# A change to a kernel

A Trainium2 kernel in raw Bass. Each change is traced through the code before it is run; then its result is given, and at the end why.

## The inputs

The reference program's inputs, by name, type and shape:

~~~text
x: float32 [4, 256, 256]
ctx_512: float32 [4, 256, 64]
g_xattn: float32 [1]
g_ffn: float32 [1]
L0_xattn_W0: float32 [8, 64, 32]
L0_xattn_a_self0: float32 [8, 32]
L0_xattn_a_neigh0: float32 [8, 32]
L0_xattn_b0: float32 [8, 32]
L0_xattn_W1: float32 [8, 256, 32]
L0_xattn_a_self1: float32 [8, 32]
L0_xattn_a_neigh1: float32 [8, 32]
L0_xattn_b1: float32 [8, 32]
L0_ffn_Wg1: float32 [8, 256]
L0_ffn_Wg2: float32 [8, 8]
L0_ffn_Wup: float32 [8, 128, 256]
L0_ffn_bup: float32 [8, 128]
L0_ffn_Wdown: float32 [8, 256, 128]
L0_ffn_bdown: float32 [8, 256]
~~~

## The kernel

This version passes the check below. Parts that the changes do not touch are left out, as marked.

~~~python
from contextlib import ExitStack
import numpy as np
import concourse.bass as bass
from concourse import mybir
ALU = mybir.AluOpType
ACT = mybir.ActivationFunctionType
AX = mybir.AxisListType
F32 = mybir.dt.float32
F32R = mybir.dt.float32r
BF16 = mybir.dt.bfloat16
I32 = mybir.dt.int32
U32 = mybir.dt.uint32
P = 128
B, N, D = 4, 256, 256
FIN = 64
H, FO = 8, 32
E, HE = 8, 128
T = B * N
NT = T // P
C = N // P
STEPS = B * E
WARM_MMS = 10
PICK_LAG = 8
# ... lines 24 to 30 stand in the diff
EPS = 1e-5
MASK = 1e10
# ... lines 33 to 35 left out
def build(nc, x, ctx_t, w0, small, w1, bias_2, b0_r, b1_r, wup, wdown, bdown_2, check_w, avec, out):
    with ExitStack() as stack:
        def sb(name, shape, dt=F32):
            return stack.enter_context(nc.sbuf_tensor(name, shape, dt))
        def sem(name):
            return stack.enter_context(nc.semaphore(name))
        x_sb = sb("x_sb", [P, NT, D])
# ... lines 43 to 48 left out
        gates = sb("gates", [P, 2])
# ... lines 50 to 53 left out
        wdown_sb = sb("wdown_sb", [P, E, D])
# ... lines 55 to 58 left out
        wdown_hi, wdown_lo = sb("wdown_hi", [P, E, D], F32R), sb("wdown_lo", [P, E, D], F32R)
# ... lines 60 to 65 left out
        ones_r = sb("ones_r", [P, N], F32R)
        pick = sb("pick", [P, E, P], F32R)
        expert_no = sb("expert_no", [P, E])
# ... lines 69 to 78 stand in the diff
        peaks = sb("peaks", [P, P])
        peak_max = sb("peak_max", [P, 1])
# ... lines 81 to 93 left out
        mv = sb("mv", [P, NT, 2])
        veps = sb("veps", [P, NT])
        nmean = sb("nmean", [P, NT])
        rstd = sb("rstd", [P, NT])
        shift = sb("shift", [P, NT])
        xn = sb("xn", [P, NT, D])
# ... lines 100 to 137 left out
        nmax = sb("nmax", [P, C])
        psum_p = sb("psum_p", [P, C])
# ... lines 140 to 146 stand in the diff
            sem(n) for n in ("ctx_ld", "ctx2_ld", "w0_ld", "small_ld", "w1_ld", "bias_ld", "wup_ld", "wdown_ld", "bdown_ld", "check_ld"))
        warm_rdy, warm_mm = sem("warm_rdy"), sem("warm_mm")
        raw_zero, ident_bf_rdy, ident_rdy, pick_raw, pick_rdy, consts_rdy, ones_r_rdy, gates_rdy, bias_zero, bdown_zero, score_zero, ctx_ones = (
            sem(n) for n in ("raw_zero", "ident_bf_rdy", "ident_rdy", "pick_raw", "pick_rdy", "consts_rdy", "ones_r_rdy",
                             "gates_rdy", "bias_zero", "bdown_zero", "score_zero", "ctx_ones"))
        wup_hi_rdy, wup_lo_rdy = sem("wup_hi_rdy"), sem("wup_lo_rdy")
# ... lines 153 to 161 stand in the diff
        peaks_part, peaks_rdy, peaks_mm, peak_max_rdy, peak_diag_rdy, peaks_all_mm, peaks_all_rdy = (
            sem(n) for n in ("peaks_part", "peaks_rdy", "peaks_mm", "peak_max_rdy", "peak_diag_rdy", "peaks_all_mm",
                             "peaks_all_rdy"))
        check_step, xsq_rdy, flag_step, good_rdy, good_mm, flag_rdy = (
            sem(n) for n in ("check_step", "xsq_rdy", "flag_step", "good_rdy", "good_mm", "flag_rdy"))
        stat_rdy, mv_rdy, veps_rdy, rstd_rdy, shift_rdy, xn_rdy, xn2_rdy, xt_mm, xt_hi_rdy, xt_lo_rdy = (
            sem(n) for n in ("stat_rdy", "mv_rdy", "veps_rdy", "rstd_rdy", "shift_rdy", "xn_rdy", "xn2_rdy", "xt_mm",
# ... lines 169 to 172 left out
        up_mm, pick_mm, silu_rdy, hid_rdy, hid_hi_rdy, hid_lo_rdy, down_mm, first_half_mm, out_rdy, stored = (
# ... lines 174 to 188 left out
        def pair(b):
            return slice(C * b, C * b + C)
        def act_out(n):
# ... lines 192 to 199 stand in the diff
            return slice(q * EQ * HE, (q + 1) * EQ * HE), slice(q * EQ, (q + 1) * EQ)
        def on_general(eng, body):
# ... lines 202 to 209 left out
        def _(sp):
            def load_x(b):
                sp.dma_start(x_sb[:, pair(b), :], x[b].rearrange("(c p) d -> p c d", p=P)).then_inc(x_in[b], 16)
            sp.dma_start(w0_sb[:], w0).then_inc(w0_ld, 16)
            load_x(0)
            sp.dma_start(w1_sb[:], w1).then_inc(w1_ld, 16)
            load_x(1)
            sp.wait_ge(bias_zero, 1)
            sp.dma_start(bias_sb[0:33:32, :], bias_2).then_inc(bias_ld, 16)
            load_x(2)
# ... lines 220 to 229 stand in the diff
                for b in range(B - 1):
                    sp.wait_ge(out_rdy, NT * run + C * (b + 1))
                    sp.dma_start(out[b].rearrange("(c p) d -> p c d", p=P), out_sb[:, pair(b), :]).then_inc(stored, 16)
                for t in range(C):
                    sp.wait_ge(out_rdy, NT * (run + 1) - C + t + 1)
                    sp.dma_start(out[B - 1, t * P:(t + 1) * P, :], out_sb[:, NT - C + t, :]).then_inc(stored, 16)
                sp.wait_ge(stored, 16 * (B - 1 + C) * (run + 1))
# ... lines 237 to 248 left out
        def row_power(pool, run, b):
            nb = run * B + b
            pool.wait_ge(veps_rdy, 2 * nb + 2)
            nc.gpsimd.tensor_tensor(rstd[:, pair(b)], veps[:, pair(b)], powers[:, 0:C], ALU.pow).then_inc(rstd_rdy, 1)
            pool.wait_ge(rstd_rdy, nb + 1)
            nc.gpsimd.tensor_tensor(shift[:, pair(b)], nmean[:, pair(b)], rstd[:, pair(b)], ALU.mult).then_inc(shift_rdy, 1)
        def scores(pool, run, b):
            nb = run * B + b
            r = pair(b)
            done = [(run * (B - 1) + b - 1) * SCORE_STEPS]
            last = done[0] + SCORE_STEPS
            def link(ins, chained=True):
                done[0] += 1
                ins.then_inc(score_step, 1)
                if chained:
                    pool.wait_ge(score_step, done[0])
            pool.wait_ge(lidx_rdy, C * (nb + 1))
            link(nc.gpsimd.tensor_copy(lidx_f[:, r, 0:2], lidx[:, r, 0:2]))
            pool.wait_ge(lth_rdy, nb + 1)
            link(nc.gpsimd.tensor_scalar(prob[:, 0, r], lth[:, r], 0.5, 0.5, ALU.mult, ALU.add), False)
            link(nc.gpsimd.tensor_scalar(prob[:, 1, r], lth[:, r], -0.5, 0.5, ALU.mult, ALU.add))
            for k in range(2):
                for t in range(C * b, C * b + C):
                    link(nc.gpsimd.tensor_scalar(hit[:, k, t, :], expert_no[:], lidx_f[:, t, k:k + 1], prob[:, k, t:t + 1],
                                                 ALU.is_equal, ALU.mult), k == 1 and t == C * b + C - 1)
            link(nc.gpsimd.tensor_tensor(score[:, r, :], hit[:, 0, r, :], hit[:, 1, r, :], ALU.add))
            link(nc.gpsimd.tensor_copy(score_hi[:, r, :], score[:, r, :]))
            if run >= 1:
                pool.wait_ge(score_mm, run * B)
            if nb == 1:
                pool.wait_ge(score_zero, 1)
            hi, whole = (v.rearrange("p t (a e) -> p t a e", a=1).broadcast_to([P, C, 2, E])
                         for v in (score_hi[:, r, :].bitcast(F32), score[:, r, :]))
            nc.gpsimd.tensor_copy(score_parts[:, r, 0:2, 0:E], hi).then_inc(score_rdy, 1)
            nc.gpsimd.tensor_tensor(score_parts[:, r, 0:2, E:2 * E], whole, hi,
                                    ALU.subtract).then_inc(score_rdy, 1)
            assert done[0] == last
        @block.gpsimd
        def _(pool):
# ... lines 288 to 307 left out
            def rows_onehot(b):
                for t in range(C * b, C * b + C):
                    pool.wait_ge(top_rdy, t + 1)
                    nc.gpsimd.tensor_scalar(onehot[:, t, :], x_sb[:, t, :], top[:, t, 0:1], None,
                                            ALU.is_equal).then_inc(onehot2_rdy, 1)
# ... lines 313 to 349 stand in the diff
                ins.then_inc(check_step, 1)
                pool.wait_ge(check_step, done[0])
# ... lines 352 to 385 left out
            scores(pool, 0, 3)
            check_rows()
            def general():
                for b in range(B):
                    row_power(pool, 1, b)
                for b in range(1, B):
                    scores(pool, 1, b)
            on_general(pool, general)
# ... lines 394 to 402 stand in the diff
            act.wait_ge(gate_in_rdy, run * B + b + 1)
            nc.scalar.activation(gate_h[:, pair(b), :], gate_in[:, pair(b), :], ACT.Tanh).then_inc(gate_h_rdy, 1)
        def act_diff(act, run, b):
            act.wait_ge(ldiff_rdy, run * B + b + 1)
            nc.scalar.activation(lth[:, pair(b)], ldiff[:, pair(b)], ACT.Tanh, scale=0.5).then_inc(lth_rdy, 1)
        def act_silu(act, run, k):
            n = run * STEPS + k
# ... lines 410 to 416 stand in the diff
            act.wait_ge(hid_rdy, n + 1)
            if n >= HID_SLOTS:
                act.wait_ge(down_mm, n - HID_SLOTS + 1)
            nc.scalar.copy(hid_hi[:, n % HID_SLOTS, :], hid[:, n % 2, :]).then_inc(hid_hi_rdy, 1)
        def act_experts(act, run, extra):
            for i in range(STEPS + PICK_LAG):
                b, e = i // E, i % E
                if i < STEPS:
                    act_silu(act, run, i)
                    if b >= 1 and e == 2:
                        act_gate(act, run, b)
                    if b >= 1 and e == 3:
# ... lines 429 to 437 stand in the diff
                if run == 0 and 12 <= i < 12 + NT:
                    t = i - 12
                    nc.scalar.activation(out_sq(t), x_sb[:, t, :], ACT.Square, accum_out=xsq[:, t:t + 1]).then_inc(xsq_rdy, 1)
# ... lines 441 to 443 left out
        def _(act):
            act.dma_start(ctx_sb[0:FIN, 0:N], ctx_t[:, 0:N]).then_inc(ctx_ld, 16)
            act.dma_start(ctx_sb[0:FIN, N:T], ctx_t[:, N:T]).then_inc(ctx2_ld, 16)
            nc.scalar.preload_act_table(ACT.Exp)
            def bias_part():
                act.wait_ge(bias_ld, 16)
# ... lines 450 to 459 stand in the diff
            def exp0(b):
                act.wait_ge(neg0_rdy, b + 1)
                nc.scalar.activation(elu_exp[:, b, :, :], elu_exp[:, b, :, :], ACT.Exp, scale=-1.0).then_inc(exp0_rdy, 1)
            def minus1(b):
                act.wait_ge(feat1_mm, b + 1)
                nc.scalar.activation(elu_exp[:, b, :, :], both(FEAT1[b]), ACT.Relu, scale=-1.0).then_inc(neg1_rdy, 1)
            def exp1(b):
                act.wait_ge(neg1_rdy, b + 1)
                nc.scalar.activation(elu_exp[:, b, :, :], elu_exp[:, b, :, :], ACT.Exp, scale=-1.0).then_inc(exp1_rdy, 1)
            def wdown_part(q):
                _, es = quarter(q)
                act.wait_ge(wdown_ld, 16)
                nc.scalar.copy(wdown_hi[:, es, :], wdown_sb[:, es, :]).then_inc(wdown_hi_rdy, 1)
            def wup_part(q):
                cols, _ = quarter(q)
                act.wait_ge(wup_ld, 16)
                nc.scalar.copy(wup_hi[:, :, cols], wup_sb[:, :, cols]).then_inc(wup_hi_rdy, 1)
# ... lines 477 to 484 left out
            minus1(0)
            exp1(0)
            turned(1)
            minus0(3)
            exp0(3)
            act.wait_ge(small_ld, 16)
# ... lines 491 to 512 stand in the diff
                    act.wait_ge(g_vec, b * VEC_GRAPH + 1)
                    nc.scalar.activation(grstd[:], gve[:], ACT.Sqrt).then_inc(g_sqrt, 1)
                    for l in range(2):
                        act.wait_ge(g_feat_mm, b * 2 + (l + 1))
                        nc.scalar.copy(feat, bank[:, 0, :]).then_inc(g_feat, 1)
                        with act.Fori(0, H) as h:
                            turn = b * (2 * H) + h + (l * H + 1)
                            act.wait_ge(g_max, turn)
# ... lines 521 to 523 left out
                            act.wait_ge(g_alpha_mm, turn)
                            nc.scalar.copy(alpha_t, bank[:, 2, :]).then_inc(g_alpha_t, 1)
                        act.wait_ge(g_z, b * 2 + (l + 1))
                        nc.scalar.activation(gneg, gz, ACT.Relu, scale=-1.0).then_inc(g_neg, 1)
                        act.wait_ge(g_neg, b * 2 + (l + 1))
                        nc.scalar.activation(gexp, gneg, ACT.Exp, scale=-1.0).then_inc(g_zexp, 1)
# ... lines 530 to 536 stand in the diff
                act_experts(act, 1, {})
            on_general(act, general)
        def pe_xt(pe, run, b):
            nb = run * B + b
            if nb == 0:
                pe.wait_ge(ident_rdy, 1)
# ... lines 543 to 550 stand in the diff
            mm.then_inc(xt_mm, 1)
        def pe_gate(pe, run, b):
            nb = run * B + b
            if nb == 0:
                pe.wait_ge(wg1_lo_rdy, 1)
            else:
                pe.wait_ge(score_t_rdy, nb)
            pe.wait_ge(xt_lo_rdy, nb + 1)
            for t in range(C):
                dst = bank[:, ROUTE, t * 2 * E:(t + 1) * 2 * E]
                for c in range(C):
                    nc.tensor.matmul(dst, xt_hi[:, b, c, t * P:(t + 1) * P], wg1_parts[:, c, :], start=(c == 0), stop=False)
                    mm = nc.tensor.matmul(dst, xt_lo[:, b, c, t * P:(t + 1) * P], wg1_parts[:, c, :],
                                          start=False, stop=(c == C - 1))
            mm.then_inc(gate_mm, 1)
        def pe_score(pe, run, b):
            pe.wait_ge(score_rdy, 2 * (run * B + b + 1))
            for t in range(C):
                mm = nc.tensor.transpose(bank[:, ROUTE, t * P:(t + 1) * P],
# ... lines 570 to 575 left out
        def pe_peaks_spread(pe):
            pe.wait_ge(peak_diag_rdy, 1)
            nc.tensor.matmul(bank[:, ROUTE, CHECK_COL:CHECK_COL + 8], ones[:], peak_diag[:, 0:8],
                             start=True, stop=True).then_inc(peaks_all_mm, 1)
        def pe_good_count(pe):
            pe.wait_ge(good_rdy, 1)
            pe.wait_ge(score_t_rdy, B)
            nc.tensor.matmul(bank[:, ROUTE, CHECK_COL:CHECK_COL + NT], ones[:], good[:],
                             start=True, stop=True).then_inc(good_mm, 1)
        def pe_up(pe, run, k):
# ... lines 586 to 600 stand in the diff
            if e == 0:
                pe.wait_ge(xt_lo_rdy, run * B + b + 1)
            for c in range(C):
                mm = nc.tensor.matmul(dst, wup_hi[:, c, cols], xt_lo[:, b, c, :], start=False, stop=(c == C - 1))
            mm.then_inc(up_mm, 1)
        def pe_pick(pe, run, k):
# ... lines 607 to 610 left out
            if n == 0:
# ... lines 612 to 619 stand in the diff
        def pe_down(pe, run, k):
            n = run * STEPS + k
            b, e = k // E, k % E
            nb = run * B + b
            if n == 0:
                pe.wait_ge(bdown_rdy, 1)
# ... lines 626 to 632 stand in the diff
            pe.wait_ge(hid_lo_rdy, n + 1)
            if e == 0 and b == B - 1:
                pe.wait_ge(silu_rdy, (run + 1) * STEPS - 1)
            for t in range(C):
                dst = down_sums(b, t)
                part = slice(t * P, (t + 1) * P)
                if e == 0:
                    nc.tensor.matmul(dst, score_t[:, b, part], bdown_parts[:], start=(t == 0 or b == B - 1), stop=False,
# ... lines 641 to 643 left out
                mm = nc.tensor.matmul(dst, hid_lo[:, n % HID_SLOTS, part], wdown_hi[:, e, :], start=False,
# ... lines 645 to 648 left out
        def pe_experts(pe, run, extra):
            for i in range(STEPS + DOWN_LAG):
                b, e = i // E, i % E
                if i < STEPS:
                    pe_up(pe, run, i)
                if PICK_LAG <= i < STEPS + PICK_LAG:
                    pe_pick(pe, run, i - PICK_LAG)
                for step in extra.get(i, ()):
                    step()
                if e == 0 and 1 <= b < B:
# ... lines 659 to 665 stand in the diff
                        pe.wait_ge(peaks_all_rdy, 1)
                    pe_score(pe, run, b)
                if run == 0 and i == 2 * E + 2:
                    pe_peaks_turn(pe)
                if run == 0 and i == 2 * E + 4:
                    pe_peaks_spread(pe)
                if run == 0 and i == STEPS + 5:
                    pe_good_count(pe)
        @block.tensor
        def _(pe):
# ... lines 676 to 682 stand in the diff
                else:
# ... lines 684 to 704 stand in the diff
                if b == 0:
# ... lines 706 to 710 left out
                for c in range(C):
                    mm = nc.tensor.matmul(both(FEAT0[b])[:, c, :], w0_sb[:, c * P:(c + 1) * P], ctx_sb[:, b * N:(b + 1) * N],
                                          start=True, stop=True)
                mm.then_inc(feat0_mm, 1)
            def feat1(b, t):
# ... lines 716 to 723 stand in the diff
                if (b, t) == (0, 0):
                    pe.wait_ge(ones_r_rdy, 1)
                    pe.wait_ge(bias_rdy, 1)
                mm = nc.tensor.matmul(dst, ones_r[:, 0:P], bias_parts[:], start=False, stop=True)
                if t == C - 1:
                    mm.then_inc(feat1_mm, 1)
# ... lines 730 to 737 stand in the diff
                    pe.wait_ge(source_rdy, b)
# ... lines 739 to 748 stand in the diff
            for _ in range(WARM_MMS):
                mm = nc.tensor.matmul(bank[:, FEAT1[1], 0:N], warm_in[:, 0:P], warm_in[:], start=True, stop=True)
            mm.then_inc(warm_mm, 1)
# ... lines 752 to 754 left out
            turn(0)
            feat1(0, 0)
            feat1(0, 1)
            twice_part(0)
            feat0(3)
            turn(1)
            feat1(1, 0)
# ... lines 762 to 779 stand in the diff
                        if l == 0:
# ... lines 781 to 783 left out
                        for j in range(C):
                            dst = bank[:, 0, j * D:(j + 1) * D]
                            if l == 0:
                                mm = nc.tensor.matmul(dst, ctxt_b[:, j * P:(j + 1) * P], w0_sb[0:FIN, :], start=True, stop=True)
                            else:
                                for c in range(C):
                                    mm = nc.tensor.matmul(dst, gh_t[:, c, j * P:(j + 1) * P], w1_sb[:, c, :],
                                                          start=(c == 0), stop=(c == C - 1))
                        mm.then_inc(g_feat_mm, 1)
                        with pe.Fori(0, H) as h:
                            turn = b * (2 * H) + h + (l * H + 1)
                            pe.wait_ge(g_diag, turn)
                            for j in range(C):
                                mm = nc.tensor.matmul(bank[:, 1, j * P:(j + 1) * P], ones[:], diag[:, j, :],
# ... lines 798 to 800 left out
                            for i in range(C):
                                for j in range(C):
                                    mm = nc.tensor.transpose(bank[:, 2, j * N + i * P:j * N + (i + 1) * P],
# ... lines 804 to 806 left out
                            for i in range(C):
                                for j in range(C):
                                    mm = nc.tensor.matmul(bank[:, 3, bass.ds(h * FO + i * D, FO)],
# ... lines 810 to 813 left out
                        if l == 0:
                            pe.wait_ge(g_h, b * 2 + 1)
                            for i in range(C):
                                for c in range(C):
                                    mm = nc.tensor.transpose(bank[:, 4, c * N + i * P:c * N + (i + 1) * P],
# ... lines 819 to 824 left out
        def dve_stats(dve, run, b):
            for t in range(C * b, C * b + C):
                if run == 0:
                    dve.wait_ge(xa_rdy, t + 1)
                nc.vector.bn_stats(stat[:, t, :], xa[:, t, :]).then_inc(stat_rdy, 1)
            for t in range(C * b, C * b + C):
                dve.wait_ge(stat_rdy, NT * run + t + 1)
                nc.vector.bn_aggr(mv[:, t, :], stat[:, t, :]).then_inc(mv_rdy, 1)
            dve.wait_ge(mv_rdy, C * (run * B + b + 1))
            nc.vector.tensor_scalar(veps[:, pair(b)], mv[:, pair(b), 1], EPS, None, ALU.add).then_inc(veps_rdy, 1)
# ... lines 835 to 842 stand in the diff
        def dve_gate_sum(dve, run, b):
            dve.wait_ge(gate_mm, run * B + b + 1)
            nc.vector.tensor_reduce(gate_in[:, pair(b), :],
                                    bank[:, ROUTE, 0:C * 2 * E].rearrange("p (t k e) -> p t e k", t=C, k=2),
                                    AX.X, ALU.add).then_inc(gate_in_rdy, 1)
        def dve_logits(dve, run, b):
            nb = run * B + b
            r = pair(b)
# ... lines 851 to 930 left out
        def dve_experts(dve, run, extra):
            for i in range(STEPS + PICK_LAG + 1):
                b, e = i // E, i % E
                if PICK_LAG <= i < STEPS + PICK_LAG:
                    dve_weigh(dve, run, i - PICK_LAG)
                if i > PICK_LAG:
                    dve_weigh_lo(dve, run, i - PICK_LAG - 1)
                if e == 1 and 1 <= b < B:
                    dve_gate_sum(dve, run, b)
                if e == 2 and 1 <= b < B:
                    dve_logits(dve, run, b)
                for step in extra.get(i, ()):
# ... lines 943 to 949 stand in the diff
            dve_finish(dve, run, B - 1)
        @block.vector
        def _(dve):
# ... lines 953 to 959 left out
            def rows_top(b):
                dve.wait_ge(x_in[b], 16)
                for t in range(C * b, C * b + C):
                    nc.vector.max(top[:, t, :], x_sb[:, t, :]).then_inc(top_rdy, 1)
            def rows_onehot(b):
                for t in range(C * b, C * b + C):
# ... lines 966 to 974 stand in the diff
                                               in1=both(FEAT0[b]), op0=ALU.add, op1=ALU.max).then_inc(h1_rdy, 1)
            def elu1(b):
                dve.wait_ge(exp1_rdy, b + 1)
                nc.vector.scalar_tensor_tensor(out=elu_exp[:, b, :, :], in0=elu_exp[:, b, :, :], scalar=-1.0,
                                               in1=both(FEAT1[b]), op0=ALU.add, op1=ALU.max).then_inc(z_rdy, 1)
            def gated(b):
# ... lines 981 to 989 stand in the diff
                    nc.vector.scalar_tensor_tensor(out=xa[:, C * b + t, :], in0=bank[:, GATHER[b][t], t * D:(t + 1) * D],
                                                   scalar=gates[:, 0:1], in1=x_sb[:, C * b + t, :],
                                                   op0=ALU.mult, op1=ALU.add).then_inc(xa_rdy, 1)
            rows_top(0)
            rows_onehot(0)
            dve.wait_ge(bias_hi_rdy, 1)
            nc.vector.tensor_tensor(bias_parts[32:33, :], bias_sb[32:33, :], bias_parts[32:33, :].bitcast(F32),
                                    ALU.subtract).then_inc(bias_rdy, 1)
            elu0(0)
            rows_top(1)
            elu0(1)
# ... lines 1001 to 1013 stand in the diff
            dve.wait_ge(wg1_hi_rdy, 1)
            nc.vector.tensor_tensor(wg1_parts[:, :, E:2 * E], wg1_sb, wg1_parts[:, :, 0:E].bitcast(F32),
# ... lines 1016 to 1029 stand in the diff
                dve.wait_ge(check_ld, 32)
                dve.wait_ge(peaks_part, 1)
                nc.vector.tensor_reduce(peaks[0:FIN, 0:1], ctx_sb[0:FIN, :], AX.X, ALU.max, apply_absolute_value=True).then_inc(peaks_part, 1)
                nc.vector.tensor_reduce(colsum[:, 0:2], w0t, AX.X, ALU.add, apply_absolute_value=True).then_inc(peaks_part, 1)
                nc.vector.tensor_reduce(colsum[:, 2:4], w1t, AX.X, ALU.add, apply_absolute_value=True).then_inc(peaks_part, 1)
                nc.vector.tensor_reduce(peaks[0:H, 3:7], a_sb[:], AX.X, ALU.add, apply_absolute_value=True).then_inc(peaks_part, 1)
# ... lines 1036 to 1045 left out
            def check_peaks_all():
                dve.wait_ge(peaks_all_mm, 1)
                nc.vector.tensor_copy(peaks_all[:], bank[:, ROUTE, CHECK_COL:CHECK_COL + 8]).then_inc(peaks_all_rdy, 1)
            def check_flag():
                dve.wait_ge(good_mm, 1)
                nc.vector.tensor_reduce(flag_f[:], bank[:, ROUTE, CHECK_COL:CHECK_COL + NT], AX.X, ALU.min).then_inc(flag_step, 1)
                dve.wait_ge(flag_step, 1)
# ... lines 1053 to 1060 stand in the diff
                for t in range(NT):
                    nc.vector.bn_stats(xstat[:, t, :], x_sb[:, t, :]).then_inc(g_stat, 1)
# ... lines 1063 to 1066 left out
                with dve.Fori(0, B) as b:
# ... lines 1068 to 1074 left out
                    for c in range(C):
                        rows = x_sb[:, bass.ds(b * C + c, 1), :].rearrange("p a n -> p (a n)")
# ... lines 1077 to 1173 left out
    args.append(nc.dram_tensor(_OUT[0], _OUT[1], F32, kind="ExternalOutput").ap())
# ... lines 1175 to 1180 left out
~~~

## The check

Each version is built for the chip and then run in the instruction-level simulator with its race detector on. The run must end, and the outputs must be finite and agree with the reference within bounds. A version can fail by a data race, a semaphore race, a deadlock, NaN or inf, wrong values, a read of memory that it has not written, or a refusal by the build. The simulator fills memory that was never written with NaN and refuses most reads of bytes that still belong to an earlier tile.

## Change 1, to the kernel above

~~~diff
--- before.py
+++ after.py
@@ -24,7 +24,11 @@
 DOWN_LAG = PICK_LAG + 3
 SILU_SLOTS = PICK_LAG + 2
 HID_SLOTS = 4
-SCORE_PLACE = (3, 6, 6, 6)
+SCORE_PLACE = (5, 6, 6, 6)
+NORM_PLACE = (3, 2, 2, None)
+XT_PLACE = (6, 4, 4, None)
+XT_LOW_PLACE = (6, 5, 5, None)
+FIRST_PICKED = 2
 WQ = 4
 EQ = E // WQ
 KS = 32 + 2 * E
@@ -69,10 +73,14 @@
         warm_in = sb("warm_in", [P, N], F32R)
         powers = sb("powers", [P, 2 * NT])
         top = sb("top", [P, NT, 8])
-        onehot = sb("onehot", [P, NT, N], BF16)
-        onehot_t = sb("onehot_t", [P, B, C, N], BF16)
-        source = sb("source", [P, C, N])
-        source_next = sb("source_next", [P, B - 1, C, N])
+        onehot = sb("onehot", [P, C * FIRST_PICKED, N], BF16)
+        onehot_t = sb("onehot_t", [P, FIRST_PICKED, C, N], BF16)
+        source = sb("source", [P, FIRST_PICKED, C, N])
+        leader = sb("leader", [P, NT, 8], U32)
+        leader2 = sb("leader2", [P, NT, 8], U32)
+        rows = sb("rows", [P, B, C, N])
+        leader_hbm = {b: nc.dram_tensor(f"leader_hbm{b}", [N, 8], U32) for b in range(FIRST_PICKED, B)}
+        z_hbm = {b: nc.dram_tensor(f"z_hbm{b}", [N, D], F32) for b in range(FIRST_PICKED, B)}
         elu_exp = sb("elu_exp", [P, B, C, N])
         h1 = sb("h1", [P, B, C, N])
         xa = sb("xa", [P, NT, D])
@@ -140,7 +148,7 @@
         rsum = sb("rsum", [P, C])
         bank = stack.enter_context(nc.psum_tensor("bank", [P, 8, 512], F32))
         CHECK_COL = C * P
-        TURN, TWICE, FEAT0, FEAT1, GATHER = (2, 2, 2, 7), (0, 0, 6, 7), (6, 7, 4, 6), (1, 3, 1, 3), ((4, 5), (1, 1), (6, 6), (7, 7))
+        TURN, TWICE, FEAT0, FEAT1, GATHER = 2, 0, (6, 7, 4, 6), (1, 3, 7, 6), ((4, 5), (1, 1))
         XT, ROUTE, UP, PICK, DOWN = 0, 2, (4, 5), (1, 3), (6, 7)
         x_in = [sem(f"x_in{b}") for b in range(B)]
         ctx_ld, ctx2_ld, w0_ld, small_ld, w1_ld, bias_ld, wup_ld, wdown_ld, bdown_ld, check_ld = (
@@ -153,9 +161,11 @@
         wdown_hi_rdy, wdown_lo_rdy, bdown_hi_rdy, bdown_rdy, wg1_hi_rdy, wg1_lo_rdy, bias_hi_rdy, bias_rdy = (
             sem(n) for n in ("wdown_hi_rdy", "wdown_lo_rdy", "bdown_hi_rdy", "bdown_rdy", "wg1_hi_rdy", "wg1_lo_rdy",
                              "bias_hi_rdy", "bias_rdy"))
-        top_rdy, onehot_rdy, onehot2_rdy, turn_mm, onehot_t_rdy, onehot_t2_rdy, twice_mm, source0_rdy, source_rdy = (
-            sem(n) for n in ("top_rdy", "onehot_rdy", "onehot2_rdy", "turn_mm", "onehot_t_rdy", "onehot_t2_rdy", "twice_mm",
-                             "source0_rdy", "source_rdy"))
+        top_rdy, onehot_rdy, onehot2_rdy, turn_mm, onehot_t_rdy, twice_mm, source0_rdy, source_rdy, leader_rdy = (
+            sem(n) for n in ("top_rdy", "onehot_rdy", "onehot2_rdy", "turn_mm", "onehot_t_rdy", "twice_mm",
+                             "source0_rdy", "source_rdy", "leader_rdy"))
+        leader_st, leader2_ld, z_st, rows_ld = ({b: sem(f"{n}{b}") for b in range(FIRST_PICKED, B)}
+                                                for n in ("leader_st", "leader2_ld", "z_st", "rows_ld"))
         feat0_mm, neg0_rdy, exp0_rdy, h1_rdy = (sem(n) for n in ("feat0_mm", "neg0_rdy", "exp0_rdy", "h1_rdy"))
         feat1_mm, neg1_rdy, exp1_rdy, z_rdy, gather_mm, xa_rdy = (
             sem(n) for n in ("feat1_mm", "neg1_rdy", "exp1_rdy", "z_rdy", "gather_mm", "xa_rdy"))
@@ -192,8 +202,10 @@
             return act_sb[:, n % SILU_SLOTS, :]
         def down_sums(b, t):
             return bank[:, UP[0], 0:D] if (b, t) == (B - 1, 1) else bank[:, DOWN[b % 2], t * D:(t + 1) * D]
-        def turned_bank(b):
-            return bank[:, TURN[b], 0:N].bitcast(BF16).rearrange("p (c n) -> p c n", c=C)
+        def turned_bank():
+            return bank[:, TURN, 0:N].bitcast(BF16).rearrange("p (c n) -> p c n", c=C)
+        def up_bank(n):
+            return PICK[1] if n == 2 else UP[n % 2]
         def both(k):
             return bank[:, k, :].rearrange("p (c n) -> p c n", c=C)
         def quarter(q):
@@ -220,10 +232,20 @@
             sp.dma_start(small_sb[:], small).then_inc(small_ld, 16)
             load_x(3)
             sp.dma_start(wup_sb[:], wup).then_inc(wup_ld, 16)
-            sp.dma_start(wdown_sb[:], wdown).then_inc(wdown_ld, 16)
             sp.wait_ge(bdown_zero, 1)
             sp.dma_start(bdown_sb[0:2 * E, :], bdown_2).then_inc(bdown_ld, 16)
             sp.dma_start(bdown_sb[32:KS, :], bdown_2).then_inc(bdown_ld, 16)
+            def leader_out(b):
+                sp.wait_ge(leader_rdy, C * (b + 1 - FIRST_PICKED))
+                sp.dma_start(leader_hbm[b][:].rearrange("(c p) k -> p c k", p=P), leader[:, pair(b), :]).then_inc(leader_st[b], 16)
+            def z_out(b):
+                sp.wait_ge(z_rdy, b + 1)
+                sp.dma_start(z_hbm[b][:].rearrange("(c p) d -> p c d", p=P), elu_exp[:, b, :, :]).then_inc(z_st[b], 16)
+            leader_out(2)
+            sp.dma_start(wdown_sb[:], wdown).then_inc(wdown_ld, 16)
+            leader_out(3)
+            z_out(2)
+            z_out(3)
             sp.dma_start(check_sb[:], check_w).then_inc(check_ld, 16)
             sp.dma_start(a_sb[:], avec.rearrange("k h o -> h k o")).then_inc(check_ld, 16)
             def store(run):
@@ -313,37 +335,41 @@
             pool.wait_ge(pick_raw, 2)
             nc.gpsimd.tensor_copy(pick[:], pick_f).then_inc(pick_rdy, 1)
             rows_onehot(1)
-            rows_onehot(2)
             def wup_part(q):
                 cols, _ = quarter(q)
                 pool.wait_ge(wup_hi_rdy, q + 1)
                 nc.gpsimd.tensor_tensor(wup_lo[:, :, cols], wup_sb[:, :, cols], wup_hi[:, :, cols].bitcast(F32),
                                         ALU.subtract).then_inc(wup_lo_rdy, 1)
-            def wdown_part(q):
-                _, es = quarter(q)
-                pool.wait_ge(wdown_hi_rdy, q + 1)
-                nc.gpsimd.tensor_tensor(wdown_lo[:, es, :], wdown_sb[:, es, :], wdown_hi[:, es, :].bitcast(F32),
-                                        ALU.subtract).then_inc(wdown_lo_rdy, 1)
-            wup_part(0)
-            row_power(pool, 0, 0)
-            rows_onehot(3)
-            wup_part(1)
-            wup_part(2)
-            row_power(pool, 0, 1)
-            wup_part(3)
-            wdown_part(0)
-            wdown_part(1)
-            row_power(pool, 0, 2)
+            def leaders(b):
+                pool.wait_ge(leader_st[b], 16)
+                for t in range(C * b, C * b + C):
+                    nc.gpsimd.indirect_dma_start(leader2[:, t, :], None, leader_hbm[b][:],
+                                                 bass.IndirectOffsetOnAxis(leader[:, t, 0:1], 0)).then_inc(leader2_ld[b], 16)
+            def fetch(b):
+                pool.wait_ge(leader2_ld[b], 16 * C)
+                pool.wait_ge(z_st[b], 16)
+                for t in range(C):
+                    nc.gpsimd.indirect_dma_start(rows[:, b, t, :], None, z_hbm[b][:],
+                                                 bass.IndirectOffsetOnAxis(leader2[:, C * b + t, 0:1], 0)).then_inc(rows_ld[b], 16)
             pool.wait_ge(bdown_ld, 32)
             nc.gpsimd.tensor_copy(bdown_parts[:], bdown_sb[:]).then_inc(bdown_hi_rdy, 1)
             pool.wait_ge(bdown_hi_rdy, 1)
             nc.gpsimd.tensor_tensor(bdown_parts[32:KS, :], bdown_sb[32:KS, :], bdown_parts[32:KS, :].bitcast(F32),
                                     ALU.subtract).then_inc(bdown_rdy, 1)
             pool.wait_ge(bdown_rdy, 1)
-            wdown_part(2)
-            wdown_part(3)
+            wup_part(0)
+            wup_part(1)
+            row_power(pool, 0, 0)
+            leaders(2)
+            wup_part(2)
+            wup_part(3)
+            leaders(3)
+            row_power(pool, 0, 1)
+            fetch(2)
+            fetch(3)
+            row_power(pool, 0, 2)
+            scores(pool, 0, 1)
             row_power(pool, 0, 3)
-            scores(pool, 0, 1)
             done = [0]
             def link(ins):
                 done[0] += 1
@@ -394,9 +420,9 @@
         def act_xt(act, run, b):
             act.wait_ge(xt_mm, run * B + b + 1)
             nc.scalar.copy(xt_hi[:, b, :, :], both(XT)).then_inc(xt_hi_rdy, 1)
-        def act_norm(act, run, b, tiles):
+        def act_norm(act, run, b):
             act.wait_ge(shift_rdy, run * B + b + 1)
-            for t in tiles:
+            for t in range(C):
                 nc.scalar.activation(xn[:, C * b + t, :], xa[:, C * b + t, :], ACT.Identity, bias=shift[:, C * b + t:C * b + t + 1],
                                      scale=rstd[:, C * b + t:C * b + t + 1]).then_inc(xn2_rdy, 1)
         def act_gate(act, run, b):
@@ -410,7 +436,7 @@
             act.wait_ge(up_mm, n + 1)
             if n >= SILU_SLOTS:
                 act.wait_ge(hid_rdy, n - SILU_SLOTS + 1)
-            nc.scalar.activation(act_out(n), bank[:, UP[n % 2], 0:N], ACT.Silu,
+            nc.scalar.activation(act_out(n), bank[:, up_bank(n), 0:N], ACT.Silu,
                                  bias=bup_sb[:, k % E:k % E + 1]).then_inc(silu_rdy, 1)
         def act_hid(act, run, k):
             n = run * STEPS + k
@@ -429,9 +455,9 @@
                         act_diff(act, run, b)
                 if i >= PICK_LAG:
                     act_hid(act, run, i - PICK_LAG)
-                if e == 2 and b + 1 < B:
-                    act_norm(act, run, b + 1, range(C))
-                if e == 4 and b + 1 < B:
+                if b + 1 < B and e == NORM_PLACE[b]:
+                    act_norm(act, run, b + 1)
+                if b + 1 < B and e == XT_PLACE[b]:
                     act_xt(act, run, b + 1)
                 for step in extra.get(i, ()):
                     step()
@@ -450,10 +476,10 @@
                 nc.scalar.copy(bias_parts[:], bias_sb[:]).then_inc(bias_hi_rdy, 1)
             def turned(b):
                 act.wait_ge(turn_mm, b + 1)
-                nc.scalar.copy(onehot_t[:, b, :, :], turned_bank(b)).then_inc(onehot_t_rdy, 1)
+                nc.scalar.copy(onehot_t[:, b, :, :], turned_bank()).then_inc(onehot_t_rdy, 1)
             def source_copy(b):
                 act.wait_ge(twice_mm, b + 1)
-                nc.scalar.copy(source_next[:, b - 1, :, :], both(TWICE[b])).then_inc(source_rdy, 1)
+                nc.scalar.copy(source[:, b, :, :], both(TWICE)).then_inc(source_rdy, 1)
             def minus0(b):
                 act.wait_ge(feat0_mm, b + 1)
                 nc.scalar.activation(elu_exp[:, b, :, :], both(FEAT0[b]), ACT.Relu, scale=-1.0).then_inc(neg0_rdy, 1)
@@ -491,22 +517,20 @@
             nc.scalar.activation(gates[:], small_sb[:, PK_GATE:PK_BUP], ACT.Tanh).then_inc(gates_rdy, 1)
             wup_part(0)
             wup_part(1)
+            wup_part(2)
+            wup_part(3)
             source_copy(1)
             minus1(1)
-            act_norm(act, 0, 0, (1,))
             exp1(1)
-            source_copy(2)
+            minus1(2)
             act_xt(act, 0, 0)
-            wup_part(2)
-            minus1(2)
             exp1(2)
+            minus1(3)
             act_gate(act, 0, 0)
-            minus1(3)
-            act_diff(act, 0, 0)
             exp1(3)
             nc.scalar.preload_act_table(ACT.Silu)
-            wup_part(3)
-            act_experts(act, 0, {0: [lambda: source_copy(3)], 1: [lambda: wdown_part(0)],
+            act_diff(act, 0, 0)
+            act_experts(act, 0, {1: [lambda: wdown_part(0)],
                                  3: [lambda: wdown_part(1)], 5: [lambda: wdown_part(2)], 7: [lambda: wdown_part(3)]})
             def general():
                 with act.Fori(0, B) as b:
@@ -530,7 +554,6 @@
                         if l == 0:
                             act.wait_ge(g_h_mm, b + 1)
                             nc.scalar.copy(gh_t, bank[:, 4, :]).then_inc(g_h_t, 1)
-                act_norm(act, 1, 0, (1,))
                 act_xt(act, 1, 0)
                 act_gate(act, 1, 0)
                 act_diff(act, 1, 0)
@@ -543,8 +566,10 @@
                 pe.wait_ge(source_rdy, 1)
             else:
                 pe.wait_ge(xt_lo_rdy, nb)
-            pe.wait_ge(xn_rdy, run + 1)
-            pe.wait_ge(xn2_rdy, run * (NT - 1) + C * (b + 1) - 1)
+            if b == 0:
+                pe.wait_ge(xn_rdy, C * (run + 1))
+            else:
+                pe.wait_ge(xn2_rdy, run * (NT - C) + C * b)
             for c in range(C):
                 for t in range(C):
                     mm = nc.tensor.transpose(both(XT)[:, c, t * P:(t + 1) * P], xn[:, C * b + t, c * P:(c + 1) * P], ident[:])
@@ -586,15 +611,19 @@
             n = run * STEPS + k
             b, e = k // E, k % E
             cols = slice(e * HE, (e + 1) * HE)
-            if n >= 2:
+            if n < 2:
+                pe.wait_ge(xa_rdy, n + 1)
+            elif n == 2:
+                pe.wait_ge(z_rdy, 2)
+            elif n == 4:
+                pe.wait_ge(silu_rdy, 1)
+            else:
                 pe.wait_ge(silu_rdy, n - 1)
-            else:
-                pe.wait_ge(xa_rdy, n + 1)
             if n < E and n % EQ == 0:
                 pe.wait_ge(wup_lo_rdy, n // EQ + 1)
             if e == 0:
                 pe.wait_ge(xt_hi_rdy, run * B + b + 1)
-            dst = bank[:, UP[n % 2], 0:N]
+            dst = bank[:, up_bank(n), 0:N]
             for c in range(C):
                 nc.tensor.matmul(dst, wup_hi[:, c, cols], xt_hi[:, b, c, :], start=(c == 0), stop=False)
                 nc.tensor.matmul(dst, wup_lo[:, c, cols], xt_hi[:, b, c, :], start=False, stop=False)
@@ -612,8 +641,6 @@
                 pe.wait_ge(pick_rdy, 1)
             if n == 0:
                 pe.wait_ge(xa_rdy, 2 * C)
-            if n == 1:
-                pe.wait_ge(z_rdy, B)
             if n >= 2:
                 pe.wait_ge(hid_rdy, n - 1)
             nc.tensor.matmul(bank[:, PICK[n % 2], 0:N], pick[:, e, :], score_t[:, b, :], start=True, stop=True).then_inc(pick_mm, 1)
@@ -626,7 +653,7 @@
             if n < E and n % EQ == 0:
                 pe.wait_ge(wdown_lo_rdy, n // EQ + 1)
             if e == 0 and nb < 2:
-                pe.wait_ge(xa_rdy, C * (3 + nb))
+                pe.wait_ge(z_rdy, B - nb)
             if e == 0 and nb >= 2:
                 pe.wait_ge(out_rdy, (nb - 1) * C)
             pe.wait_ge(hid_hi_rdy, n + 1)
@@ -659,7 +686,7 @@
                     pe_gate(pe, run, b)
                 if i >= DOWN_LAG:
                     pe_down(pe, run, i - DOWN_LAG)
-                if e == 4 and b + 1 < B:
+                if b + 1 < B and e == XT_PLACE[b]:
                     pe_xt(pe, run, b + 1)
                 if b < B and e == SCORE_PLACE[b]:
                     if run == 0 and b == 2:
@@ -676,7 +703,7 @@
             def turn(b):
                 if b == 0:
                     pe.wait_ge(ident_bf_rdy, 1)
-                elif b < 3:
+                else:
                     pe.wait_ge(onehot_t_rdy, b)
                 if b == 0:
                     pe.wait_ge(onehot_rdy, C)
@@ -684,21 +711,16 @@
                     pe.wait_ge(onehot2_rdy, C * b)
                 for i in range(C):
                     for j in range(C):
-                        mm = nc.tensor.transpose(turned_bank(b)[:, j, i * P:(i + 1) * P],
+                        mm = nc.tensor.transpose(turned_bank()[:, j, i * P:(i + 1) * P],
                                                  onehot[:, C * b + i, j * P:(j + 1) * P], ident_bf[:])
                 mm.then_inc(turn_mm, 1)
             def twice_part(b):
                 if b == 1:
                     pe.wait_ge(source0_rdy, 1)
-                if b == 2:
-                    pe.wait_ge(h1_rdy, B)
-                if b < 2:
-                    pe.wait_ge(onehot_t_rdy, b + 1)
-                else:
-                    pe.wait_ge(onehot_t2_rdy, b - 1)
+                pe.wait_ge(onehot_t_rdy, b + 1)
                 for j in range(C):
                     for k in range(C):
-                        mm = nc.tensor.matmul(both(TWICE[b])[:, j, :], onehot[:, C * b + k, j * P:(j + 1) * P], onehot_t[:, b, k, :],
+                        mm = nc.tensor.matmul(both(TWICE)[:, j, :], onehot[:, C * b + k, j * P:(j + 1) * P], onehot_t[:, b, k, :],
                                               start=(k == 0), stop=(k == C - 1))
                 mm.then_inc(twice_mm, 1)
             def feat0(b):
@@ -716,8 +738,6 @@
                 if (b, t) == (0, 0):
                     pe.wait_ge(w1_ld, 16)
                 pe.wait_ge(h1_rdy, b + 1)
-                if b >= 2:
-                    pe.wait_ge(z_rdy, b - 1)
                 dst = bank[:, FEAT1[b], t * D:(t + 1) * D]
                 for c in range(C):
                     nc.tensor.matmul(dst, h1[:, b, c, t * P:(t + 1) * P], w1_sb[:, c, :], start=(c == 0), stop=False)
@@ -730,8 +750,6 @@
             def gather(b):
                 if b == 0:
                     pe.wait_ge(h1_rdy, 3)
-                if b == 1:
-                    pe.wait_ge(z_rdy, 3)
                 if b == 0:
                     pe.wait_ge(source0_rdy, 1)
                 else:
@@ -739,10 +757,9 @@
                 pe.wait_ge(z_rdy, b + 1)
                 for t in range(C):
                     dst = bank[:, GATHER[b][t], t * D:(t + 1) * D]
-                    rows = slice(t * P, (t + 1) * P)
+                    part = slice(t * P, (t + 1) * P)
                     for j in range(C):
-                        hot = source[:, j, rows] if b == 0 else source_next[:, b - 1, j, rows]
-                        mm = nc.tensor.matmul(dst, hot, elu_exp[:, b, j, :], start=(j == 0), stop=(j == C - 1))
+                        mm = nc.tensor.matmul(dst, source[:, b, j, part], elu_exp[:, b, j, :], start=(j == 0), stop=(j == C - 1))
                     if b == 0 or t == C - 1:
                         mm.then_inc(gather_mm, 1)
             pe.wait_ge(warm_rdy, 1)
@@ -762,18 +779,14 @@
             gather(0)
             twice_part(1)
             feat1(1, 1)
-            turn(2)
             feat1(2, 0)
-            twice_part(2)
+            feat1(2, 1)
             pe_xt(pe, 0, 0)
-            feat1(2, 1)
-            turn(3)
             feat1(3, 0)
+            feat1(3, 1)
             pe_gate(pe, 0, 0)
-            feat1(3, 1)
-            twice_part(3)
             gather(1)
-            pe_experts(pe, 0, {1: [lambda: gather(2)], 4: [lambda: gather(3)]})
+            pe_experts(pe, 0, {})
             def general():
                 with pe.Fori(0, B) as b:
                     for l in range(2):
@@ -835,8 +848,9 @@
             nc.vector.tensor_scalar(nmean[:, pair(b)], mv[:, pair(b), 0], -1.0, None, ALU.mult).then_inc(veps_rdy, 1)
         def dve_norm(dve, run):
             dve.wait_ge(rstd_rdy, run * B + 1)
-            nc.vector.tensor_scalar(xn[:, 0, :], xa[:, 0, :], mv[:, 0, 0:1], rstd[:, 0:1],
-                                    ALU.subtract, ALU.mult).then_inc(xn_rdy, 1)
+            for t in range(C):
+                nc.vector.tensor_scalar(xn[:, t, :], xa[:, t, :], mv[:, t, 0:1], rstd[:, t:t + 1],
+                                        ALU.subtract, ALU.mult).then_inc(xn_rdy, 1)
         def dve_xt(dve, run, b):
             dve.wait_ge(xt_hi_rdy, run * B + b + 1)
             nc.vector.tensor_tensor(xt_lo[:, b, :, :], both(XT), xt_hi[:, b, :, :].bitcast(F32), ALU.subtract).then_inc(xt_lo_rdy, 1)
@@ -943,7 +957,7 @@
                     step()
                 if e == 4 and b >= 2:
                     dve_finish(dve, run, b - 2)
-                if b + 1 < B and e == (5 if b else 1):
+                if b + 1 < B and e == XT_LOW_PLACE[b]:
                     dve_xt(dve, run, b + 1)
                 if b < B and e == SCORE_PLACE[b]:
                     dve_scores(dve, run, b)
@@ -966,9 +980,10 @@
                     dve.wait_ge(top_rdy, t + 1)
                     nc.vector.tensor_scalar(onehot[:, t, :], x_sb[:, t, :], top[:, t, 0:1], None,
                                             ALU.is_equal).then_inc(onehot_rdy, 1)
-            def turned(b):
-                dve.wait_ge(turn_mm, b + 1)
-                nc.vector.tensor_copy(onehot_t[:, b, :, :], turned_bank(b)).then_inc(onehot_t2_rdy, 1)
+            def rows_leader(b):
+                for t in range(C * b, C * b + C):
+                    dve.wait_ge(top_rdy, t + 1)
+                    nc.vector.max_index(leader[:, t, :], top[:, t, :], x_sb[:, t, :]).then_inc(leader_rdy, 1)
             def elu0(b):
                 dve.wait_ge(exp0_rdy, b + 1)
                 nc.vector.scalar_tensor_tensor(out=h1[:, b, :, :], in0=elu_exp[:, b, :, :], scalar=-1.0,
@@ -981,9 +996,12 @@
                 if b == 0:
                     dve.wait_ge(gates_rdy, 1)
                 if b > 0:
-                    dve.wait_ge(gather_mm, C + b)
-                    nc.vector.scalar_tensor_tensor(out=xa[:, pair(b), :], in0=both(GATHER[b][0]), scalar=gates[:, 0:1],
-                                                   in1=x_sb[:, pair(b), :], op0=ALU.mult, op1=ALU.add).then_inc(xa_rdy, C)
+                    if b < FIRST_PICKED:
+                        dve.wait_ge(gather_mm, C + b)
+                    else:
+                        dve.wait_ge(rows_ld[b], 16 * C)
+                    nc.vector.scalar_tensor_tensor(out=xa[:, pair(b), :], in0=both(GATHER[b][0]) if b < FIRST_PICKED else rows[:, b, :, :],
+                                                   scalar=gates[:, 0:1], in1=x_sb[:, pair(b), :], op0=ALU.mult, op1=ALU.add).then_inc(xa_rdy, C)
                     return
                 for t in range(C):
                     dve.wait_ge(gather_mm, t + 1)
@@ -1001,13 +1019,14 @@
             rows_top(2)
             elu0(2)
             dve.wait_ge(twice_mm, 1)
-            nc.vector.tensor_copy(source[:], both(TWICE[0])).then_inc(source0_rdy, 1)
+            nc.vector.tensor_copy(source[:, 0, :, :], both(TWICE)).then_inc(source0_rdy, 1)
             elu1(0)
+            rows_leader(2)
+            elu0(3)
             rows_top(3)
-            elu0(3)
             gated(0)
             dve_stats(dve, 0, 0)
-            turned(2)
+            rows_leader(3)
             dve_norm(dve, 0)
             dve.wait_ge(small_ld, 16)
             nc.vector.tensor_copy(wg1_parts[:, :, 0:E], wg1_sb).then_inc(wg1_hi_rdy, 1)
@@ -1016,14 +1035,18 @@
                                     ALU.subtract).then_inc(wg1_lo_rdy, 1)
             elu1(1)
             dve_xt(dve, 0, 0)
-            turned(3)
             elu1(2)
+            elu1(3)
             dve_gate_sum(dve, 0, 0)
             dve_logits(dve, 0, 0)
-            dve_route(dve, 0)
-            elu1(3)
             gated(1)
             dve_stats(dve, 0, 1)
+            dve_route(dve, 0)
+            def wdown_part(q):
+                _, es = quarter(q)
+                dve.wait_ge(wdown_hi_rdy, q + 1)
+                nc.vector.tensor_tensor(wdown_lo[:, es, :], wdown_sb[:, es, :], wdown_hi[:, es, :].bitcast(F32),
+                                        ALU.subtract).then_inc(wdown_lo_rdy, 1)
             def check_peaks():
                 w0t = check_sb[:, 0:C * FIN].rearrange("p (c k) -> p c k", c=C)
                 w1t = check_sb[:, C * FIN:].rearrange("p (c k) -> p c k", c=C)
@@ -1053,8 +1076,9 @@
                 nc.vector.tensor_scalar(flag_f[:], flag_f[:], float(P), None, ALU.is_lt).then_inc(flag_step, 1)
                 dve.wait_ge(flag_step, 2)
                 nc.vector.tensor_copy(flag[:], flag_f[:]).then_inc(flag_rdy, 1)
-            dve_experts(dve, 0, {0: [lambda: gated(2), lambda: dve_stats(dve, 0, 2)],
-                                 5: [lambda: gated(3), lambda: dve_stats(dve, 0, 3)], 13: [check_peaks],
+            dve_experts(dve, 0, {3: [lambda: wdown_part(0)], 4: [lambda: wdown_part(1)], 7: [lambda: wdown_part(2)], 8: [lambda: wdown_part(3)],
+                                 9: [lambda: gated(2), lambda: dve_stats(dve, 0, 2)],
+                                 12: [lambda: gated(3), lambda: dve_stats(dve, 0, 3)], 13: [check_peaks],
                                  2 * E + 3: [check_peak_max], 2 * E + 5: [check_peaks_all], STEPS + 6: [check_flag]})
             def general():
                 nc.vector.memset(nmax[:], 0.0).then_inc(g_xa, 1)
~~~

### Trace

1. The diff, hunk by hunk:
- Constants: SCORE_PLACE[0] 3→5; new NORM_PLACE, XT_PLACE, XT_LOW_PLACE, FIRST_PICKED = 2.
- Buffers: `onehot`, `onehot_t` shrink to two graphs; `source` takes a graph index; `source_next` goes; new `leader`, `leader2`, `rows`, `leader_hbm`, `z_hbm`.
- Banks: TURN = 2, TWICE = 0, FEAT1 = (1,3,7,6), GATHER only for graphs 0 and 1.
- Semaphores: `onehot_t2_rdy` goes; `leader_rdy`, `leader_st`, `leader2_ld`, `z_st`, `rows_ld` arrive.
- `up_bank(n)`: bank 3 for n = 2.
- SP: `leader_out`, `z_out`, wdown load moved.
- Pool: `leaders`, `fetch` by indirect DMA, wdown_lo leaves, order changes.
- ACT: norm for both tiles, none for graph 0; order of the opening sequence changes.
- PE: waits in `pe_xt`, `pe_up`, `pe_pick`, `pe_down`, `feat1`, `gather`; order changes.
- DVE: `dve_norm` over C tiles, `rows_leader`, `gated` from `rows`, wdown_lo, order changes.

2. Space: per partition, onehot 4096→2048, onehot_t 4096→2048, source 2048→4096, source_next −6144, leader and leader2 +512, rows +8192. The net is +512 bytes, small.

3. Index path. Does `rows` hold the same rows as the old matmul gather? Source is onehot applied twice, so row i takes leader[leader[i]]. `max_index` writes `leader[:, t, :]`, after `top_rdy` t+1. `leader_out(2)` waits `leader_rdy` 2, `leader_out(3)` waits 4. `leader_hbm[b]` has row c*128+p, and `leaders` gathers by `leader[:, t, 0:1]`, giving leader[leader[i]]. `z_hbm` is laid out in the same row order from `elu_exp[:, b]` after `z_rdy` 3 or 4. `fetch` waits for 32 on `leader2_ld[b]`, the full sum of two DMAs, and for `z_st[b]` 16. `gated` waits 32 on `rows_ld[b]`. The DMA page of the Trainium skill says only the full increment shows that data has landed, and indirect DMA belongs on GPSIMD; both hold. Each buffer is written before its read.

4. UP banks. n=0 uses bank 4 after `xa_rdy` 1 (GATHER[0][0] = 4 read). n=1 uses bank 5 after `xa_rdy` 2. n=2 uses bank 3, FEAT1[1], after `z_rdy` 2. n=3 uses bank 5 after `silu_rdy` 2. n=4 uses bank 4 after `silu_rdy` 1, its last user being n=0. n=5 waits 4. Pick n=1 writes bank 3 at i=9, and `pe_up` at 9 has waited `silu_rdy` 8, past the Silu of n=2. These are ordered.

5. Other banks. FEAT1[2] = 7 follows FEAT0[1] = 7 through `h1_rdy` 3. FEAT1[3] = 6 follows FEAT0[3] = 6 through `h1_rdy` 4. GATHER[1] = bank 1 needs FEAT1[0] read: `z_rdy` 2 gives it. Pick n=0 in bank 1 waits `xa_rdy` 4, which gated(1) completes. Down nb=0 in bank 6 waits `z_rdy` 4; nb=1 in bank 7 waits 3. XT in bank 0 waits `source_rdy` 1. TURN for graph 1 waits `onehot_t_rdy` 1. ROUTE in bank 2 follows `twice_part(1)`, which waited `onehot_t_rdy` 2. No bank clash found.

6. Norm counts. `dve_norm` increments `xn_rdy` twice per run and `pe_xt` waits C*(run+1) = 2. ACT adds C per graph 1..3, 6 per run; graph 1 waits 2, graph 3 waits 6, graph 1 of run 1 waits 6+2 = 8. These agree.

7. SP and Pool order. Pool waits `bdown_ld` 32; SP issues those DMAs before `leader_out(2)`, so no loop there. `wup_part(0..3)` on Pool needs ACT's four, now all ahead of `source_copy(1)`, which need only `wup_ld`. `leaders(2)` needs `rows_leader(2)`, after elu1(0); `leaders(3)` needs `rows_leader(3)`, after gated(0). Both precede `dve_norm`, which needs `rstd_rdy` 1, issued by Pool before `leaders(2)`. No cycle among these.

8. ACT opening order after the change: `source_copy(1)`, `minus1(1)`, `exp1(1)`, `minus1(2)`, `act_xt(0)`, `exp1(2)`, `minus1(3)`, `act_gate(act, 0, 0)`, `exp1(3)`, preload, `act_diff`. DVE order: `elu1(1)`, `dve_xt(0)`, `elu1(2)`, `elu1(3)`, `dve_gate_sum(0)`, `dve_logits(0)`, `gated(1)`. Can ACT and DVE hold each other here?

9. Trip through the first parts. `elu1(1)` waits `exp1_rdy` 2, given by ACT `exp1(1)`. `act_xt(0)` waits `xt_mm` 1; PE `pe_xt` waits `xn_rdy` 2 and `source_rdy` 1, both issued. `dve_xt(0)` waits `xt_hi_rdy` 1, given. `elu1(2)` waits `exp1_rdy` 3, given by `exp1(2)`. PE goes through `feat1(3, 0)` and `feat1(3, 1)` after `h1_rdy` 4, and ACT's `minus1(3)` waits `feat1_mm` 4. PE then does `pe_gate(0)` after `xt_lo_rdy` 1.

10. Now DVE stands at `elu1(3)`: `dve.wait_ge(exp1_rdy, b + 1)` = 4. The fourth increment comes from ACT `exp1(3)`. ACT stands before it at `act_gate(act, 0, 0)`: `act.wait_ge(gate_in_rdy, run * B + b + 1)` = 1. The increment `.then_inc(gate_in_rdy, 1)` is in `dve_gate_sum`, whose first call is placed after `elu1(3)` on DVE. ACT waits for DVE's `dve_gate_sum(0)`, and DVE waits for ACT's `exp1(3)`.

11. Could either wait be met otherwise? `exp1_rdy` at that point is 3, from exp1(0), exp1(1) and exp1(2); no other printed line increments it. `gate_in_rdy` is 0; its only printed increment is in `dve_gate_sum`. A wait stands in the engine's own in-order stream, and both helpers emit straight into that stream, so neither engine passes it. Before the change, DVE did `dve_gate_sum(0)`, `dve_logits(0)`, `dve_route`, and only then `elu1(3)`, which let ACT go by; that order was turned round while ACT's `act_gate` stayed ahead of `exp1(3)`. The cycle is real and has no dependence on timing.

12. Remaining places. wdown on DVE: quarters at i = 3, 4, 7, 8 wait `wdown_hi_rdy` 1..4, from ACT at steps 1, 3, 5, 7, while `pe_down` starts at i = 11. gated(2) at i=9 feeds `row_power(0, 2)`, with XT of graph 2 at step 12. None of these is reached.

13. Weighing. The bank and count checks close, and no earlier race shows in the printed lines. The certain fault is the ACT–DVE cycle over `gate_in_rdy` 1 and `exp1_rdy` 4, met in the opening of run 0 on every schedule. The forecast is that the run stops with ACT at `act_gate(0)` and DVE at `elu1(3)`, and PE, Pool and SP waiting behind them.

Verdict before the run: it deadlocks (chance of passing: 3 in 100).

### Result

The version deadlocked.

~~~text
DeadlockException: Deadlock detected!
simulate(): machine quiescent with 40 timeline(s) still parked — deadlock:
  core 0 I-1127: parked on SemWait { wait: SyncWait { sync_type: semaphore, id: 202, ant_name: Some("silu_rdy"), wait_mode: sem_ge_imm, wait_value: Some(2), wait_reg: None }, receive_overhead_ns: 29 }
  core 0 I-191: parked on SemWait { wait: SyncWait { sync_type: semaphore, id: 180, ant_name: Some("veps_rdy"), wait_mode: sem_ge_imm, wait_value: Some(4), wait_reg: None }, receive_overhead_ns: 35 }
  core 0 I-2609: parked on SemWait { wait: SyncWait { sync_type: semaphore, id: 161, ant_name: Some("exp1_rdy"), wait_mode: sem_ge_imm, wait_value: Some(4), wait_reg: None }, receive_overhead_ns: 7 }
[cut]
~~~

## Trying a fix

Step 10 found it. The message's `exp1_rdy` 4 is DVE's `elu1(3)`; `veps_rdy` 4 is Pool's `row_power(0, 1)`, and `silu_rdy` 2 is PE's `pe_up` at n = 3, both queued behind the cycle. The message is cut before any `gate_in_rdy` line. `exp1(3)` must precede `act_gate`.

~~~diff
--- before.py
+++ after.py
@@ -527,6 +527,6 @@
             exp1(2)
             minus1(3)
+            exp1(3)
             act_gate(act, 0, 0)
-            exp1(3)
             nc.scalar.preload_act_table(ACT.Silu)
             act_diff(act, 0, 0)
~~~

`exp1(3)` needs only ACT's own `neg1_rdy` 4, so `elu1(3)` can finish and DVE can reach `dve_gate_sum`, which releases `act_gate`; `act_diff` still follows. DVE keeps the early `z_rdy` 4 for `z_out(3)`. No count, bank or buffer changes. The remaining risk is a fault the deadlock hid: the indirect DMAs, the wdown_lo quarters on DVE, or an ordering in left-out lines. The counts checked close, so passing is likely. Chance of passing: 85 in 100.

The patched version passed the check.

The pass confirms that the patch cures the fault and that no hidden fault trips the check; the patched version was not run on a chip. Graph 0's Tanh gives up its place ahead of `exp1(3)`. "`exp1(3)` must precede `act_gate`" is false: by the code, placing `dve_gate_sum(dve, 0, 0)` before `elu1(3)` on DVE should also do, which no run tested.

## Why change 1 failed

The rule comes from the code: waits and increments across the engines' in-order streams must form no cycle. In the passing kernel ACT also had `act_gate` before `exp1(3)`, and was protected because DVE ran `dve_gate_sum(dve, 0, 0)` before `elu1(3)`. A chip would hang too, since the Trainium skill's hang page names an unsatisfiable set of semaphore waits as a cause of hangs.

The trace in hindsight. The forecast was right, and by the real cause. Steps 10 and 11 decided it, and they hold. The message names DVE's wait outright; the printed part does not show ACT's wait on `gate_in_rdy`, so that half rests on the code, and the pass after swapping two ACT calls bears it out. Step 13's view that PE and Pool wait behind the pair also fits. Step 7 cleared the Pool and SP order without the left-out line that gives `bdown_zero`; the parked `row_power(pool, 0, 1)` shows that Pool had passed `bdown_ld`. The failing run did not settle the bank, index and count checks of steps 3 to 6, but the patched version keeps those lines and passes.

To carry over. When a change moves calls within the engines' streams, list the new orders side by side and check, for each wait, that the increment it needs does not stand, directly or through other engines, behind a wait on something that the waiting engine issues only after that wait.
